# A change to a kernel

A Trainium2 kernel in Tile for eight cores. Each change is traced through the code before it is run; then its result is given, and at the end why.

## The inputs

From the reference program:

~~~python
kernel_name = 'mk_conv_preact_d2_conv_nchw512_d53f94'
~~~

The reference program's inputs, by name, type and shape, before any split over the cores:

~~~text
x: bfloat16 [2, 512, 64, 64]
L0_conv_ln_w: bfloat16 [512]
L0_conv_ln_b: bfloat16 [512]
L0_conv_in_proj_w: bfloat16 [2048, 512]
L0_conv_conv_w: bfloat16 [1024, 4]
L0_conv_conv_b: bfloat16 [1024]
L0_conv_x_proj_w: bfloat16 [64, 1024]
L0_conv_dt_proj_w: bfloat16 [1024, 32]
L0_conv_dt_proj_b: bfloat16 [1024]
L0_conv_A_log: bfloat16 [1024, 16]
L0_conv_D_skip: bfloat16 [1024]
L0_conv_out_proj_w: bfloat16 [512, 1024]
L1_conv_w_qkv: bfloat16 [1536, 512]
L1_conv_w_out: bfloat16 [512, 512]
L1_conv_b_out: bfloat16 [512]
~~~

## The kernel

This version passes the check below. Parts that the changes do not touch are left out, as marked.

~~~python
import concourse.bass as bass
import concourse.tile as tile
from contextlib import ExitStack
from concourse import mybir
from concourse.kernels.custom_comms.mesh import (
    tile_mesh_allgather_device,
    tile_mesh_alltoall_device,
)
BF = mybir.dt.bfloat16
F32 = mybir.dt.float32
H16 = mybir.dt.float16
ALU = mybir.AluOpType
AF = mybir.ActivationFunctionType
AX = mybir.AxisListType
RG = [list(range(8))]
L = 4096
T = 512
NCH = L // T
N = 16
NP = N // 2
CH = [(0, 1), (1, 2), (3, 2), (5, 2), (7, 1)]
def input_shard_spec():
    return {}
def kernel(tc, ins, outs):
    nc = tc.nc
    PE, V, S, G, SP = nc.tensor, nc.vector, nc.scalar, nc.gpsimd, nc.sync
    with tc.manual_schedule(engines={mybir.EngineType.Activation}):
        body(tc, nc, PE, V, S, G, SP, ins, outs)
def body(tc, nc, PE, V, S, G, SP, ins, outs):
    out = outs[0]
    x = ins["x"]
    pid = nc.sync.partition_id()
    bidx = pid // 4
    d0 = (pid % 4) * 256
    pidv = nc.vector.partition_id()
    b4 = (pidv // 4) * 4
    def P0(n):
        return ins["L0_conv_" + n]
    def P1(n):
        return ins["L1_conv_" + n]
    with ExitStack() as top:
        cst = top.enter_context(tc.sbuf_pool(name="cst", bufs=1))
        misc = top.enter_context(tc.psum_pool(name="misc", bufs=2))
        dram = top.enter_context(tc.tile_pool(name="dram", bufs=2, space=bass.MemoryType.DRAM))
        alt = {"pool": None, "i": 0}
        def mps(shape, dt=F32):
            if alt["pool"] is not None:
                alt["i"] += 1
                if alt["i"] % 2:
                    return alt["pool"].tile(shape, dt, tag=alt["tag"], name="m")
            return misc.tile(shape, dt, tag="m", name="m")
        def ctile(shape, dt, name):
            return cst.tile(shape, dt, name=name)
        def rsqrt_eps(dst, src, tmp, eps):
            S.activation(tmp, src, AF.Ln, bias=eps)
            S.activation(dst, tmp, AF.Exp, scale=-0.5)
        def lnexp():
            S.preload_act_table_set("natural_log_exp_and_others")
        lnexp()
        late = {}
        bo = ctile([128, 4], F32, "bo")
        eps5 = ctile([128, 1], F32, "eps5")
        ident = ctile([128, 128], BF, "ident")
        identh = ctile([128, 128], H16, "identh")
        gm = ctile([128, 128], F32, "gm")
        lp = top.enter_context(tc.sbuf_pool(name="late", bufs=1, side="right"))
        x2 = lp.tile([128, 4, 2, T], BF, name="x2")
        pro_st = ExitStack()
        pro = pro_st.enter_context(tc.sbuf_pool(name="pro", bufs=1, side="right"))
        with ExitStack() as ph1:
            big = ph1.enter_context(tc.sbuf_pool(name="big", bufs=1))
            ck = ph1.enter_context(tc.sbuf_pool(name="ck", bufs=2))
            wk = ph1.enter_context(tc.sbuf_pool(name="wk", bufs=3))
            scs = ExitStack()
# ... lines 75 to 77 left out
            ddr = ph1.enter_context(tc.tile_pool(name="ddr", bufs=1, space=bass.MemoryType.DRAM))
            alt["pool"] = psb
            alt["tag"] = "bp"
            def bt(shape, dt, name):
                return big.tile(shape, dt, name=name)
            xst = [ck.tile([128, 4, T], BF, name="xst", tag="xq", bufs=3) for _ in range(2)]
            xsv = x[bass.ds(bidx, 1), :, bass.ds((pid % 4) * 16, 16), :].rearrange("b (g p) h w -> p (b g) (h w)", p=128)
            for i in range(2):
                for hf in range(2):
                    SP.dma_start(out=xst[i][:, 2 * hf:2 * hf + 2, :], in_=xsv[:, 2 * hf:2 * hf + 2, i * T:(i + 1) * T])
            xv = x[bass.ds(bidx, 1), :, :, :].rearrange("b (g p) h w -> p (b g) (h w)", p=128)
            state = {p: {} for p in range(NCH)}
            st_c = {c: {} for c in range(len(CH))}
            def load(p):
                xc = ck.tile([128, 4, T], BF, name="xc")
                SP.dma_start(out=xc[:], in_=xv[:, :, p * T:(p + 1) * T])
                state[p]["xc"] = xc
            wsrc = ck.tile([128, 4, 512], BF, name="wsrc", tag="xq", bufs=3)
            SP.dma_start(out=wsrc[:, 0:2, :],
                         in_=P0("in_proj_w")[bass.ds(d0, 256), :].rearrange("(k p) c -> p k c", p=128))
            SP.dma_start(out=wsrc[:, 2:4, :],
                         in_=P0("in_proj_w")[bass.ds(d0 + 1024, 256), :].rearrange("(k p) c -> p k c", p=128))
            load(0)
            V.memset(eps5[:], 1e-5)
            V.memset(ident[:], 1.0)
            G.affine_select(out=ident[:], in_=ident[:], pattern=[[-1, 128]], compare_op=ALU.is_equal,
                            fill=0.0, base=0, channel_multiplier=1)
            V.tensor_copy(identh[:], ident[:])
            V.memset(gm[:], 1.0 / 16.0)
            G.affine_select(out=gm[:], in_=gm[:], pattern=[[-16, 8], [0, 16]], compare_op=ALU.is_ge,
                            fill=0.0, base=0, channel_multiplier=1)
            G.affine_select(out=gm[:], in_=gm[:], pattern=[[16, 8], [0, 16]], compare_op=ALU.is_ge,
                            fill=0.0, base=15, channel_multiplier=-1)
            o512 = pro.tile([128, 128], F32, name="o512")
            V.memset(o512[:], 1.0 / 512.0)
            onesh = bt([128, 128], H16, "onesh")
            V.memset(onesh[:], 1.0)
            def loadvec(src, shape, name):
                t = bt(shape, BF, name + "_b")
                SP.dma_start(out=t[:], in_=src)
                f = bt(shape, F32, name)
                V.tensor_copy(f[:], t[:])
                return t, f
# ... lines 121 to 124 left out
            wxp = pro.tile([64, 256], BF, name="wxp")
            SP.dma_start(out=wxp[:], in_=P0("x_proj_w")[:, bass.ds(d0, 256)])
            wdt = pro.tile([128, 2, 128], BF, name="wdt")
# ... lines 128 to 138 left out
            zt = sc.tile([128, 2, 8, 128], H16, name="zt", tag="dg", bufs=8)
            V.memset(zt[:], 0.0)
            dgd = []
            for j in range(NP):
                d_ = ddr.tile([128 * 2049], H16, name=f"dgd{j}")
# ... lines 144 to 146 left out
            bst1 = pro.tile([128, 3, 2, 6], F32, name="bst1")
            mv1 = pro.tile([128, 3, 2], F32, name="mv1")
            junk = psb.tile([128, T], F32, name="junk", tag="bp")
# ... lines 150 to 164 left out
            sta1 = pro.tile([128, 8, 8], F32, name="sta1")
            tile_mesh_allgather_device(tc, sta1[:], stq[:].rearrange("p a b -> p (a b)"), "R p f -> S p R f", replica_groups=RG)
            def transpose_to(dst_list, src_list, eng):
                ps = mps([128, 128 * len(src_list)], BF)
                for i, s_ in enumerate(src_list):
                    PE.transpose(ps[0:s_.shape[1], i * 128:i * 128 + s_.shape[0]], s_, ident[0:s_.shape[0], 0:s_.shape[0]])
                for dst, sl in dst_list:
                    if eng == "v":
                        V.tensor_copy(dst, ps[sl])
                    else:
                        S.activation(dst, ps[sl], AF.Copy)
            wT = pro.tile([128, 4, 512], BF, name="wT")
# ... lines 177 to 185 left out
            A = alog
# ... lines 187 to 200 left out
            def square(p, eng):
                xq = ck.tile([128, 4, T], BF, name="xq", tag="xq", bufs=3)
                xc = state[p]["xc"]
                if eng == "v":
                    V.tensor_mul(xq[:], xc[:], xc[:])
                else:
                    S.activation(xq[:], xc[:], AF.Square)
                state[p]["xq"] = xq
# ... lines 209 to 259 left out
            def ln_a(p):
                xc, xq = state[p]["xc"], state[p]["xq"]
                ps = mps([128, 4, 3])
                for tb in range(4):
                    for cb in range(4):
                        PE.matmul(ps[:, tb, 0:2], xc[:, cb, tb * 128:(tb + 1) * 128], scc[:, cb, 0:2], start=cb == 0, stop=cb == 3)
                    for cb in range(4):
                        PE.matmul(ps[:, tb, 2:3], xq[:, cb, tb * 128:(tb + 1) * 128], scc[:, cb, 2:3], start=cb == 0, stop=cb == 3)
                state[p]["lps"] = ps
            def ln_d(p):
                ps = state[p]["lps"]
                ts = wk.tile([128, 4, 4], F32, name="ts", bufs=2)
                mu, e2, nv = ts[:, 0, :], ts[:, 1, :], ts[:, 2, :]
                V.tensor_reduce(out=e2, in_=ps[:, :, 1:3], axis=AX.X, op=ALU.add)
                V.tensor_scalar(mu, ps[:, :, 0], O12[:, 0:1], None, ALU.add)
                V.scalar_tensor_tensor(nv, mu, -1.0, mu, ALU.mult, ALU.mult)
                V.scalar_tensor_tensor(nv, e2, O12[:, 1:2], nv, ALU.add, ALU.add)
                V.tensor_scalar(nv, nv, 0.0, None, ALU.max)
                state[p]["ts"] = ts
            def ln_b(p):
                ts = state[p]["ts"]
                mu, nv, r = ts[:, 0, :], ts[:, 2, :], ts[:, 3, :]
                S.activation(nv, nv, AF.Ln, bias=eps5[:])
                S.activation(r, nv, AF.Exp, scale=-0.5, bias=lsb[:])
            def ln_e(p):
                ts = state[p]["ts"]
                mu, r = ts[:, 0, :], ts[:, 3, :]
                rr2 = wk.tile([128, 4, 2], H16, name="rr2", bufs=2)
                V.tensor_mul(rr2[:, :, 0], mu, r)
                V.tensor_copy(rr2[:, :, 1], r)
                dgr = wk.tile([128, 4, 128], H16, name="dgr", bufs=2)
                for tb in range(4):
                    V.tensor_scalar(dgr[:, tb, :], identh[:], r[:, tb:tb + 1], None, ALU.mult)
                state[p].update(rr2=rr2, dgr=dgr)
            def ln_c(p):
                rr2, dgr = state[p]["rr2"], state[p]["dgr"]
                rp = mps([128, T])
                PE.matmul(rp[:], onesh[:], dgr[:].rearrange("p a b -> p (a b)"), start=True, stop=True)
                rwp = mps([2, T])
                for tb in range(4):
                    PE.matmul(rwp[:, tb * 128:(tb + 1) * 128], rr2[:, tb, :], identh[:], start=True, stop=True)
                def e():
                    rb = ck.tile([128, T], H16, name="rb", bufs=2)
                    S.activation(rb[:], rp[:], AF.Copy)
                    rw = ck.tile([2, T], H16, name="rw", bufs=2)
                    S.activation(rw[:], rwp[:], AF.Copy)
                    state[p].update(rb=rb, rw=rw)
                return e
            def mkxr(p):
                xr = ck.tile([128, 4, T], H16, name="xr", tag="xq", bufs=3)
                V.tensor_tensor(xr[:], state[p]["xc"][:], state[p]["rb"][:].unsqueeze(1).to_broadcast([128, 4, T]), ALU.mult)
                state[p].update(xr=xr)
            def inproj(p, o):
                s_ = state[p]
                q = mps([128, T])
                for cb in range(4):
                    PE.matmul(q[:], wTs[:, cb, o * 128:(o + 1) * 128], s_["xr"][:, cb, :], start=cb == 0, stop=False)
                PE.matmul(q[:], c12[:, o * 128:(o + 1) * 128], s_["rw"][:], start=False, stop=True)
                return q
            def cstart(c):
                s_ = st_c[c]
                s_["xs"] = ck.tile([128, 2, 2 * T], H16, name="xs")
                s_["zs"] = ck.tile([128, 2, 2 * T], H16, name="zs")
            ev = {}
            def mkxin(p):
                xi = ck.tile([128, 2, T + 3], H16, name="xin")
                if p == 0:
                    V.memset(xi[:, :, 0:3], 0.0)
                else:
                    S.activation(xi[:, :, 0:3], state[p - 1]["xin"][:, :, T:T + 3], AF.Copy)
                state[p]["xin"] = xi
            def xin(p, o):
                q = inproj(p, o)
                return lambda: S.activation(state[p]["xin"][:, o, 3:3 + T], q[:], AF.Identity, bias=c3[:, o:o + 1])
            def zin(c, i, k):
                q = inproj(CH[c][0] + i, 2 + k)
                return lambda: S.activation(st_c[c]["zs"][:, k, i * T:(i + 1) * T], q[:], AF.Identity, bias=c3[:, 2 + k:3 + k])
            def conv(c, i, k, fn=AF.Identity):
                xi = state[CH[c][0] + i]["xin"]
                q = mps([128, T])
                for j in range(4):
                    PE.matmul(q[:], cdg[:, k, j, :], xi[:, k, j:j + T], start=j == 0, stop=j == 3)
                return lambda: S.activation(st_c[c]["xs"][:, k, i * T:(i + 1) * T], q[:], fn, bias=cb_[:, k:k + 1])
            def silu_x(c):
                W = CH[c][1] * T
                for k in range(2):
                    t_ = st_c[c]["xs"]
                    S.activation(t_[:, k, 0:W], t_[:, k, 0:W], AF.Silu)
            def silu_z(c):
                W = CH[c][1] * T
                for k in range(2):
                    t_ = st_c[c]["zs"]
                    S.activation(t_[:, k, 0:W], t_[:, k, 0:W], AF.Silu)
            def xproj(c, i):
                s_ = st_c[c]
                if i == 0:
                    s_["xd"] = ck.tile([64, 2 * T], H16, name="xd", tag="sm", bufs=2)
                xs = s_["xs"]
                q = mps([64, T])
                for k in range(2):
                    PE.matmul(q[:], wxpT[:, k, :], xs[:, k, i * T:(i + 1) * T], start=k == 0, stop=k == 1)
                def e():
                    S.activation(s_["xd"][:, i * T:(i + 1) * T], q[:], AF.Copy)
                    if i == CH[c][1] - 1:
                        xgather(c)
                return e
            def xgather(c):
                p0, np_ = CH[c]
                s_ = st_c[c]
                agd = dram.tile([8, 64, np_ * T], H16, name=f"agd{np_}")
                tile_mesh_allgather_device(tc, agd[:], s_["xd"][:, 0:np_ * T], "R p c -> S R p c", replica_groups=RG, stream="xd")
                pd = ck.tile([128, 2, 2 * T], H16, name="pd", bufs=1)
                SP.dma_start(out=pd[:, :, 0:np_ * T],
                             in_=agd[bass.ds(bidx * 4, 4), :, :].rearrange("(j r) p c -> (r p) j c", j=2))
                s_.update(pd=pd)
            def bmm(c):
                np_ = CH[c][1]
                s_ = st_c[c]
                pd = s_["pd"]
                q = mps([128, 8, N])
                for tb in range(4 * np_):
                    for j in range(2):
                        PE.matmul(q[:, tb, :], pd[:, j, tb * 128:(tb + 1) * 128], selB[:], start=j == 0, stop=j == 1)
                s_["bT"] = ck.tile([128, 8, N], H16, name="bT", bufs=1)
                return lambda: S.activation(s_["bT"][:, 0:4 * np_, :], q[:, 0:4 * np_, :], AF.Copy)
            def cmm(c, i):
                np_ = CH[c][1]
                s_ = st_c[c]
                pd = s_["pd"]
                if i == 0:
                    s_["cc"] = ck.tile([N, 2 * T], BF, name="cc", tag="sm", bufs=2)
                q = mps([N, T])
                for j in range(2):
                    PE.matmul(q[:], selC[:], pd[:, j, i * T:(i + 1) * T], start=j == 0, stop=j == 1)
                def e():
                    S.activation(s_["cc"][:, i * T:(i + 1) * T], q[:], AF.Copy)
                    if i == np_ - 1:
                        s_["cd"] = dram.tile([N, 2 * T], BF, name="cd")
                        SP.dma_start(out=s_["cd"][:, 0:np_ * T], in_=s_["cc"][:, 0:np_ * T])
                return e
            def dtmm(c, k, i, fn=AF.Identity):
                s_ = st_c[c]
                if i == 0:
                    s_.setdefault("delta", []).append(ck.tile([128, 2 * T], F32, name="delta", bufs=3))
                q = mps([128, T])
                for j in range(2):
                    PE.matmul(q[:], wdtT[:, k, :], s_["pd"][:, j, i * T:(i + 1) * T], start=j == 0, stop=j == 1)
                return lambda: S.activation(s_["delta"][k][:, i * T:(i + 1) * T], q[:], fn, bias=dtb[:, k:k + 1])
            def splus(c):
                W = CH[c][1] * T
                for k in range(2):
                    d_ = st_c[c]["delta"][k]
                    S.activation(d_[:, 0:W], d_[:, 0:W], AF.Softplus)
                lnexp()
            def mkdu(c, k):
                s_ = st_c[c]
                W = CH[c][1] * T
                du = ck.tile([128, 2 * T], H16, name="du", tag="sm", bufs=2)
                V.tensor_mul(du[:, 0:W], s_["delta"][k][:, 0:W], s_["xs"][:, k, 0:W])
                s_.setdefault("du", []).append(du)
            def mkduT(c, k):
                s_ = st_c[c]
                np_ = CH[c][1]
                du = s_["du"][k]
                pt = mps([128, 8, 128], H16)
                for tb in range(4 * np_):
                    PE.transpose(pt[:, tb, :], du[:, tb * 128:(tb + 1) * 128], identh[:])
                def e():
                    duT = ck.tile([128, 8, 128], H16, name="duT", bufs=3)
                    S.activation(duT[:, 0:4 * np_, :], pt[:, 0:4 * np_, :], AF.Copy)
                    s_.setdefault("duT", []).append(duT)
                return e
            def bcl(c, j, direct=False):
                p0, np_ = CH[c]
                s_ = st_c[c]
                W = np_ * T
                tb = 4 * np_
                dg = sc.tile([128, 2, 8, 128], H16, name="dg", bufs=8)
                if direct:
                    for i in range(2):
                        n = 2 * j + i
                        G.affine_select(out=dg[:, i, 0:tb, :], in_=s_["bT"][:, 0:tb, n:n + 1].to_broadcast([128, tb, 128]),
                                        pattern=[[0, tb], [1, 128]], compare_op=ALU.is_equal, fill=0.0, base=0,
                                        channel_multiplier=-1)
                else:
                    dv = dgd[j][:].rearrange("(p f) -> p f", f=2049)[:, 0:2048].rearrange("p (i t f) -> p i t f", i=2, f=128)[:, :, 0:tb, 0]
                    for i in range(2):
                        SP.dma_start(out=dv[:, i, :], in_=s_["bT"][:, 0:tb, 2 * j + i])
                cbc = sc.tile([128, 2, 2 * T], BF, name="cbc", bufs=8)
                SP.dma_start(out=cbc[:, :, 0:W], in_=s_["cd"][2 * j:2 * j + 2, 0:W].partition_broadcast(128))
                if not direct:
                    rv = dgd[j][0:128 * 2048].rearrange("(p i t f) -> p i t f", i=2, f=128, t=8)
                    SP.dma_start(out=dg[:, :, 0:tb, :], in_=rv[:, :, 0:tb, :])
                s_.setdefault("dg", []).append(dg)
                s_.setdefault("cbc", []).append(cbc)
            pend = []
            ys = {}
            def flush():
                c, k, n, g_ = pend.pop(0)
                np_ = CH[c][1]
                if n == 0:
                    ys[c, k] = y = psy.tile([128, 2 * T], F32, name="y")
                    for i in range(np_):
                        PE.matmul(y[:, i * T:(i + 1) * T], ddg[:, k, :], st_c[c]["xs"][:, k, i * T:(i + 1) * T], start=True, stop=False)
                y = ys[c, k]
                for i in range(np_):
                    PE.matmul(y[:, i * T:(i + 1) * T], ident[:], g_[:, i * T:(i + 1) * T], start=False, stop=n == N - 1)
                if n == N - 1:
                    gate(c, k)
            def gate(c, k):
                np_ = CH[c][1]
                s_ = st_c[c]
                W = np_ * T
                yg = ck.tile([128, 2, T], BF, name="yg")
                V.tensor_mul(yg[:, 0:np_, :], ys[c, k][:, 0:W].rearrange("p (i t) -> p i t", t=T),
                             s_["zs"][:, k, 0:W].rearrange("p (i t) -> p i t", t=T))
                ya = ck.tile([128, 8, np_, 64], BF, name=f"ya{np_}")
                tile_mesh_alltoall_device(tc, ya[:], yg[:, 0:np_, :], "R p k (S f) -> S p R k f", replica_groups=RG, stream="ya")
                s_.setdefault("ya", []).append(ya)
            def main(c, hooks):
                np_ = CH[c][1]
                s_ = st_c[c]
                W = np_ * T
                for st in range(2 * N):
# ... lines 484 to 486 left out
                    if n % 2 == 0:
                        hp = sc.tile([128, 2, 2 * T], BF, name="hp", bufs=2)
                    dg = s_["dg"][n // 2]
                    bp = psb.tile([128, 2 * T], F32, name="bp", tag="bp")
                    for tb in range(4 * np_):
                        PE.matmul(bp[:, tb * 128:(tb + 1) * 128], s_["duT"][k][:, tb, :], dg[:, n % 2, tb, :],
                                  start=True, stop=True)
                    if len(pend) >= 3:
                        flush()
                    a = sc.tile([128, 2 * T], F32, name="a", bufs=4)
                    S.activation(a[:, 0:W], s_["delta"][k][:, 0:W], AF.Exp, scale=A[:, k, n:n + 1])
                    h = hp[:, n % 2, 0:W]
                    V.tensor_tensor_scan(h, a[:, 0:W], bp[:, 0:W], hlast[:, k, n:n + 1], ALU.mult, ALU.add)
                    g = sc.tile([128, 2 * T], BF, name="g", bufs=4)
                    G.tensor_tensor(g[:, 0:W], h, s_["cbc"][n // 2][:, n % 2, 0:W], ALU.mult)
                    pend.append((c, k, n, g))
                    if n % 2 == 1:
                        G.tensor_copy(hlast[:, k, n - 1:n + 1], hp[:, :, W - 1])
            def xoload(c):
                p0, np_ = CH[c]
                xo = ck.tile([128, 4, 2, 2, 64], BF, name="xo", bufs=1)
                for g_ in range(4):
                    for b in range(2):
                        SP.dma_start(out=xo[:, g_, b, 0:np_, :],
                                     in_=x[b, g_ * 128:(g_ + 1) * 128, :, :].rearrange("p (c s) w -> p c s w", s=8)[:, p0:p0 + np_, bass.ds(pid, 1), :]
                                     .rearrange("p c s w -> p c (s w)"))
                st_c[c]["xo"] = xo
            def post(c, b):
                p0, np_ = CH[c]
                ya, xo = st_c[c]["ya"], st_c[c]["xo"]
                woT = late["woT"]
                W = np_ * 64
                p = mps([128, 4, 128])
                for o in range(4):
                    for i in range(8):
                        k, r = i // 4, i % 4
                        PE.matmul(p[:, o, 0:W], woT[:, 2 * r + k, o * 128:(o + 1) * 128],
                                  ya[k][:, 4 * b + r, :, :].rearrange("p i f -> p (i f)"),
                                  start=i == 0, stop=i == 7)
                return lambda: V.tensor_add(x2[:, :, b, p0 * 64:p0 * 64 + W], p[:, :, 0:W],
                                            xo[:, :, b, 0:np_, :].rearrange("p g i f -> p g (i f)"))
            def open_late():
                alt["pool"] = None
                pro_st.close()
                lq = ph1.enter_context(tc.sbuf_pool(name="lq", bufs=1, side="right", reuse_waits="tile"))
                late["woT"] = lq.tile([128, 8, 512], BF, name="woT")
            def wload(hf):
                late["ws", hf] = ck.tile([128, 4, 512], BF, name="ws", tag="xq", bufs=3)
                SP.dma_start(out=late["ws", hf][:], in_=P0("out_proj_w")[:, hf * 512:(hf + 1) * 512].rearrange("(o p) c -> p o c", p=128))
            def wtr(i):
                ps = mps([128, 512], BF)
                for o in range(4):
                    PE.transpose(ps[:, o * 128:(o + 1) * 128], late["ws", i // 4][:, o, i % 4 * 128:(i % 4 + 1) * 128], ident[:])
                return lambda: S.activation(late["woT"][:, i, :], ps[:], AF.Copy)
            def w2load(j):
                ws = ck.tile([128, 4, 512], BF, name="w2s", tag="xc")
                w_ = P1("w_qkv")[j * 512:(j + 1) * 512, :] if j < 3 else P1("w_out")[:, :]
                SP.dma_start(out=ws[:], in_=w_.rearrange("(o p) c -> p o c", p=128))
                late["w2s", j] = ws
            def w2tr(j, cb):
                if cb == 0:
                    late["w2", j] = ck.tile([128, 4, 512], H16, name="w2T", tag="xq", bufs=3) if j < 3 else \
                        ck.tile([128, 4, 512], H16, name="w2T", tag="pd", bufs=1)
                ps = mps([128, 512], BF)
                for o in range(4):
                    PE.transpose(ps[:, o * 128:(o + 1) * 128], late["w2s", j][:, o, cb * 128:(cb + 1) * 128], ident[:])
                return lambda: S.activation(late["w2", j][:, cb, :], ps[:], AF.Copy)
            def phase2():
                w2 = ph1.enter_context(tc.sbuf_pool(name="w2", bufs=1, reuse_waits="tile"))
                ps2 = ph1.enter_context(tc.psum_pool(name="ps2", bufs=6))
                late["w2p"] = w2
                def qps(shape, dt=F32):
                    return ps2.tile(shape, dt, tag="m2", name="m2")
                def wt(shape, dt, name):
                    return w2.tile(shape, dt, name=name)
                bst = wt([128, 4, 2, 2, 6], F32, "bst")
                c7 = CH[-1][0] * 64
                for g_ in range(4):
                    for b in range(2):
                        V.bn_stats(bst[:, g_, b, 0, :], x2[:, g_, b, 0:c7])
                xoload(NC_ - 1)
                for b in range(2):
                    now(post(NC_ - 1, b))
                mv = wt([128, 2, 4, 2], F32, "mv")
                for b in range(2):
                    for g_ in range(4):
                        V.bn_stats(bst[:, g_, b, 1, :], x2[:, g_, b, c7:T])
                        V.bn_aggr(mv[:, b, g_, :], bst[:, g_, b, :, :])
                mvf = mv[:].rearrange("p b g s -> p (b g) s")
                sq = wt([128, 8], F32, "sq")
                V.tensor_mul(sq[:], mvf[:, :, 0], mvf[:, :, 0])
                st2 = wt([128, 2, 8], F32, "st2")
                V.tensor_copy(st2[:, 0, :], mvf[:, :, 0])
                V.tensor_add(st2[:, 1, :], mvf[:, :, 1], sq[:])
                sta = wt([128, 8, 16], F32, "sta")
                tile_mesh_allgather_device(tc, sta[:], st2[:].rearrange("p a b -> p (a b)"), "R p f -> S p R f", replica_groups=RG)
                gp = qps([128, 16])
                for r_ in range(8):
                    PE.matmul(gp[:], gm[:], sta[:, r_, :], start=r_ == 0, stop=r_ == 7)
                mE2 = wt([128, 16], F32, "mE2")
                V.tensor_scalar(mE2[:], gp[:], 1.0 / 8, None, ALU.mult)
                q2 = wt([128, 8], F32, "q2")
                V.tensor_mul(q2[:], mE2[:, 0:8], mE2[:, 0:8])
                V.tensor_sub(q2[:], mE2[:, 8:16], q2[:])
                V.tensor_scalar(q2[:], q2[:], 0.0, None, ALU.max)
                s2 = wt([128, 8], F32, "s2")
                rsqrt_eps(s2[:], q2[:], q2[:], eps5[:])
                o2 = wt([128, 8], F32, "o2")
                V.scalar_tensor_tensor(o2[:], mE2[:, 0:8], -1.0, s2[:], ALU.mult, ALU.mult)
                xn = wt([128, 8, T], H16, "xn")
                wq, wk_, wv, wo2T = (late["w2", j] for j in range(4))
                for b in range(2):
                    for g_ in range(4):
                        i = b * 4 + g_
                        V.tensor_scalar(xn[:, i, :], x2[:, g_, b, :], s2[:, i:i + 1], o2[:, i:i + 1], ALU.mult, ALU.add)
                mx = wt([128, 8], F32, "mx")
                nmx = wt([128, 8], F32, "nmx")
                ek = w2.tile([128, 8, T], H16, name="ek", tag="t1")
                ssum = wt([128, 8], F32, "ssum")
                for i in range(8):
                    b, o = i // 4, i % 4
                    p = qps([128, T])
                    for cb in range(4):
                        PE.matmul(p[:], wk_[:, cb, o * 128:(o + 1) * 128], xn[:, b * 4 + cb, :], start=cb == 0, stop=cb == 3)
                    V.tensor_reduce(out=mx[:, i:i + 1], in_=p[:], axis=AX.X, op=ALU.max)
                    V.tensor_scalar(nmx[:, i:i + 1], mx[:, i:i + 1], -1.0, None, ALU.mult)
                    S.activation(ek[:, i, :], p[:], AF.Exp, bias=nmx[:, i:i + 1], accum_out=ssum[:, i:i + 1])
                mxa = wt([128, 8, 8], F32, "mxa")
                tile_mesh_allgather_device(tc, mxa[:], mx[:], "R p f -> S p R f", replica_groups=RG)
                vT = wt([128, 2, 4, 512], H16, "vT")
                for b in range(2):
                    for tb in range(4):
                        p = qps([128, 512])
                        for cb in range(4):
                            PE.matmul(p[:], xn[:, b * 4 + cb, tb * 128:(tb + 1) * 128], wv[:, cb, :], start=cb == 0, stop=cb == 3)
                        V.tensor_copy(vT[:, b, tb, :], p[:])
                ekT = w2.tile([128, 2, 4, 512], H16, name="ekT", tag="t2")
                for b in range(2):
                    for tb in range(4):
                        pt = qps([128, 4, 128], H16)
                        for o in range(4):
                            PE.transpose(pt[:, o, :], ek[:, b * 4 + o, tb * 128:(tb + 1) * 128], identh[:])
                        S.activation(ekT[:, b, tb, :], pt[:].rearrange("p a b -> p (a b)"), AF.Copy)
                gmx = wt([128, 8], F32, "gmx")
                V.tensor_reduce(out=gmx[:], in_=mxa[:].rearrange("p r f -> p f r"), axis=AX.X, op=ALU.max)
                V.tensor_sub(gmx[:], mx[:], gmx[:])
                wgt = wt([128, 8], F32, "wgt")
                S.activation(wgt[:], gmx[:], AF.Exp)
                V.tensor_mul(ssum[:], ssum[:], wgt[:])
                ssa = wt([128, 8, 8], F32, "ssa")
                tile_mesh_allgather_device(tc, ssa[:], ssum[:], "R p f -> S p R f", replica_groups=RG)
                cx = wt([128, 8, 64], BF, "cx")
                for b in range(2):
                    p = qps([128, 4, 128])
                    for o in range(4):
                        for tb in range(4):
                            PE.matmul(p[:, o, :], ekT[:, b, tb, o * 128:(o + 1) * 128], vT[:, b, tb, o * 128:(o + 1) * 128],
                                      start=tb == 0, stop=tb == 3)
                    for h in range(2):
                        ps_ = slice(h * 64, h * 64 + 64)
                        V.tensor_tensor(cx[ps_, b * 4:b * 4 + 4, :], p[ps_, :, h * 64:h * 64 + 64],
                                        wgt[ps_, b * 4:b * 4 + 4].unsqueeze(2).to_broadcast([64, 4, 64]), ALU.mult)
                cxa = wt([128, 8, 512], BF, "cxa")
                tile_mesh_allgather_device(tc, cxa[:], cx[:].rearrange("p a b -> p (a b)"), "R p f -> S p R f", replica_groups=RG)
                qs = wt([128, 8, T], H16, "qs")
                for i in range(8):
                    b, o = i // 4, i % 4
                    p = qps([128, T])
                    for cb in range(4):
                        PE.matmul(p[:], wq[:, cb, o * 128:(o + 1) * 128], xn[:, b * 4 + cb, :], start=cb == 0, stop=cb == 3)
                    S.activation(qs[:, i, :], p[:], AF.Copy)
                rs = wt([128, 8], F32, "rs")
                V.tensor_reduce(out=rs[:], in_=ssa[:].rearrange("p r f -> p f r"), axis=AX.X, op=ALU.add)
                V.reciprocal(rs[:], rs[:])
                bd = wt([128, 8, 128], BF, "bd")
                G.memset(bd[:], 0.0)
                p = qps([128, 8, 64])
                for r_ in range(8):
                    PE.matmul(p[:].rearrange("p a b -> p (a b)"), ident[:], cxa[:, r_, :], start=r_ == 0, stop=r_ == 7)
                for h in range(2):
                    ps_ = slice(h * 64, h * 64 + 64)
                    V.tensor_tensor(bd[ps_, :, h * 64:h * 64 + 64], p[ps_, :, :],
                                    rs[ps_, :].unsqueeze(2).to_broadcast([64, 8, 64]), ALU.mult)
                oh = w2.tile([128, 8, T], H16, name="oh", tag="t1")
                yf = w2.tile([128, 8, T], BF, name="yf", tag="t2")
                for b in range(2):
                    for o in range(4):
                        i = b * 4 + o
                        p = qps([128, T])
                        PE.matmul(p[:], bd[:, i, :], qs[:, i, :], start=True, stop=True)
                        S.activation(oh[:, i, :], p[:], AF.Copy)
                    for o in range(4):
                        i = b * 4 + o
                        p = qps([128, T])
                        for cb in range(4):
                            PE.matmul(p[:], wo2T[:, cb, o * 128:(o + 1) * 128], oh[:, b * 4 + cb, :], start=cb == 0, stop=cb == 3)
                        V.scalar_tensor_tensor(yf[:, i, :], p[:], bo[:, o:o + 1], x2[:, o, b, :], ALU.add, ALU.add)
                        finish(b, o, yf[:, i, :])
            def finish(b, o, y_):
                fin = late["w2p"].tile([128, NCH, 8, 64], BF, name="fin", bufs=4)
                tile_mesh_allgather_device(tc, fin[:], y_.rearrange("p (c f) -> p c f", f=64), "R p c f -> S p c R f", replica_groups=RG)
                SP.dma_start(out=ov[:, o, b, :], in_=fin[:].rearrange("p c r f -> p (c r f)"))
            ov = out[:, :, :, :].rearrange("b (g p) h w -> p g b (h w)", p=128)
            def now(f):
                f()
            ln_a(0)
            ln_d(0)
            wscale()
            ln_b(0)
            ln_e(0)
            now(ln_c(0))
            mkxr(0)
            cstart(0)
            mkxin(0)
# ... lines 701 to 725 left out
            for k in range(2):
                mkdu(0, k)
                now(mkduT(0, k))
                if k == 0:
                    bcl(0, 0, True)
                    bcl(0, 1, True)
            for j in range(2, NP):
                bcl(0, j)
            open_late()
            NC_ = len(CH)
            with tc.manual_schedule(engines={mybir.EngineType.PE, mybir.EngineType.DVE}):
                for c in range(NC_):
                    hooks, first = {}, {}
                    def at(s_, f, *a):
                        hooks.setdefault(s_, []).append(lambda: f(*a))
                    def unit(s_, f, *a, lag=1):
                        box = []
                        hooks.setdefault(s_, []).append(lambda: box.append(f(*a)))
                        first.setdefault(s_ + lag, []).append(lambda: box[0]())
                    d, e = c + 1, c + 2
                    if d < NC_:
                        q0, nq = CH[d]
                        w = 3 if c == 0 else 0
                        at(3, cstart, d)
                        for i in range(nq):
# ... lines 751 to 764 left out
                        for j in range(NP):
                            at(22 + w if j else 21 + w, bcl, d, j)
                        for k in range(2):
                            for i in range(nq):
# ... lines 769 to 774 left out
                    if e < NC_:
                        r0, nr = CH[e]
                        for i in range(nr):
                            r_ = r0 + i
                            at(2 + i, load, r_)
                            at(8 + 10 * i, square, r_, "s")
                            at(17 + 3 * i, ln_a, r_)
# ... lines 782 to 816 left out
~~~

## The check

Each version is built for the chip and then run in the instruction-level simulator with its race detector on. The run must end, and the outputs must be finite and agree with the reference within bounds. A version can fail by a data race, a semaphore race, a deadlock, NaN or inf, wrong values, a read of memory that it has not written, or a refusal by the build. The simulator fills memory that was never written with NaN and refuses most reads of bytes that still belong to an earlier tile. Tile gives a tile its slot at its first write; tiles of one tag take their slots in the order in which the code first writes them, while other ready work may be reordered; a deadlock over slots is found when the kernel is built.

## Change 1, to the kernel above

~~~diff
--- before.py
+++ after.py
@@ -2,6 +2,7 @@
 import concourse.tile as tile
 from contextlib import ExitStack
 from concourse import mybir
+from concourse.libnrt import PhysicalAddress, get_dma_mask_from_physical, logical_to_physical_core_id
 from concourse.kernels.custom_comms.mesh import (
     tile_mesh_allgather_device,
     tile_mesh_alltoall_device,
@@ -13,6 +14,9 @@
 AF = mybir.ActivationFunctionType
 AX = mybir.AxisListType
 RG = [list(range(8))]
+def rank_on_chip(arm, rank):
+    base = arm.logical - arm.logical % 8
+    return logical_to_physical_core_id(base + rank, arm.node_id_4)
 L = 4096
 T = 512
 NCH = L // T
@@ -318,8 +322,8 @@
                 return q
             def cstart(c):
                 s_ = st_c[c]
-                s_["xs"] = ck.tile([128, 2, 2 * T], H16, name="xs")
-                s_["zs"] = ck.tile([128, 2, 2 * T], H16, name="zs")
+                s_["xs"] = ck.tile([128, 2, 2 * T], H16, name="xs", tag="xs")
+                s_["zs"] = ck.tile([128, 2, 2 * T], H16, name="zs", tag="zs")
             ev = {}
             def mkxin(p):
                 xi = ck.tile([128, 2, T + 3], H16, name="xin")
@@ -400,7 +404,7 @@
             def dtmm(c, k, i, fn=AF.Identity):
                 s_ = st_c[c]
                 if i == 0:
-                    s_.setdefault("delta", []).append(ck.tile([128, 2 * T], F32, name="delta", bufs=3))
+                    s_.setdefault("delta", []).append(ck.tile([128, 2 * T], F32, name="delta", tag="delta", bufs=3))
                 q = mps([128, T])
                 for j in range(2):
                     PE.matmul(q[:], wdtT[:, k, :], s_["pd"][:, j, i * T:(i + 1) * T], start=j == 0, stop=j == 1)
@@ -593,7 +597,7 @@
                 rsqrt_eps(s2[:], q2[:], q2[:], eps5[:])
                 o2 = wt([128, 8], F32, "o2")
                 V.scalar_tensor_tensor(o2[:], mE2[:, 0:8], -1.0, s2[:], ALU.mult, ALU.mult)
-                xn = wt([128, 8, T], H16, "xn")
+                xn = w2.tile([128, 8, T], H16, name="xn", tag="t3")
                 wq, wk_, wv, wo2T = (late["w2", j] for j in range(4))
                 for b in range(2):
                     for g_ in range(4):
@@ -601,7 +605,7 @@
                         V.tensor_scalar(xn[:, i, :], x2[:, g_, b, :], s2[:, i:i + 1], o2[:, i:i + 1], ALU.mult, ALU.add)
                 mx = wt([128, 8], F32, "mx")
                 nmx = wt([128, 8], F32, "nmx")
-                ek = w2.tile([128, 8, T], H16, name="ek", tag="t1")
+                ek = [ck.tile([128, 4, T], H16, name="ek", tag="delta", bufs=3) for _ in range(2)]
                 ssum = wt([128, 8], F32, "ssum")
                 for i in range(8):
                     b, o = i // 4, i % 4
@@ -610,22 +614,22 @@
                         PE.matmul(p[:], wk_[:, cb, o * 128:(o + 1) * 128], xn[:, b * 4 + cb, :], start=cb == 0, stop=cb == 3)
                     V.tensor_reduce(out=mx[:, i:i + 1], in_=p[:], axis=AX.X, op=ALU.max)
                     V.tensor_scalar(nmx[:, i:i + 1], mx[:, i:i + 1], -1.0, None, ALU.mult)
-                    S.activation(ek[:, i, :], p[:], AF.Exp, bias=nmx[:, i:i + 1], accum_out=ssum[:, i:i + 1])
+                    S.activation(ek[b][:, o, :], p[:], AF.Exp, bias=nmx[:, i:i + 1], accum_out=ssum[:, i:i + 1])
                 mxa = wt([128, 8, 8], F32, "mxa")
                 tile_mesh_allgather_device(tc, mxa[:], mx[:], "R p f -> S p R f", replica_groups=RG)
-                vT = wt([128, 2, 4, 512], H16, "vT")
+                vT = [ck.tile([128, 4, T], H16, name="vT", tag="xs") for _ in range(2)]
                 for b in range(2):
                     for tb in range(4):
                         p = qps([128, 512])
                         for cb in range(4):
                             PE.matmul(p[:], xn[:, b * 4 + cb, tb * 128:(tb + 1) * 128], wv[:, cb, :], start=cb == 0, stop=cb == 3)
-                        V.tensor_copy(vT[:, b, tb, :], p[:])
+                        V.tensor_copy(vT[b][:, tb, :], p[:])
                 ekT = w2.tile([128, 2, 4, 512], H16, name="ekT", tag="t2")
                 for b in range(2):
                     for tb in range(4):
                         pt = qps([128, 4, 128], H16)
                         for o in range(4):
-                            PE.transpose(pt[:, o, :], ek[:, b * 4 + o, tb * 128:(tb + 1) * 128], identh[:])
+                            PE.transpose(pt[:, o, :], ek[b][:, o, tb * 128:(tb + 1) * 128], identh[:])
                         S.activation(ekT[:, b, tb, :], pt[:].rearrange("p a b -> p (a b)"), AF.Copy)
                 gmx = wt([128, 8], F32, "gmx")
                 V.tensor_reduce(out=gmx[:], in_=mxa[:].rearrange("p r f -> p f r"), axis=AX.X, op=ALU.max)
@@ -640,7 +644,7 @@
                     p = qps([128, 4, 128])
                     for o in range(4):
                         for tb in range(4):
-                            PE.matmul(p[:, o, :], ekT[:, b, tb, o * 128:(o + 1) * 128], vT[:, b, tb, o * 128:(o + 1) * 128],
+                            PE.matmul(p[:, o, :], ekT[:, b, tb, o * 128:(o + 1) * 128], vT[b][:, tb, o * 128:(o + 1) * 128],
                                       start=tb == 0, stop=tb == 3)
                     for h in range(2):
                         ps_ = slice(h * 64, h * 64 + 64)
@@ -648,13 +652,13 @@
                                         wgt[ps_, b * 4:b * 4 + 4].unsqueeze(2).to_broadcast([64, 4, 64]), ALU.mult)
                 cxa = wt([128, 8, 512], BF, "cxa")
                 tile_mesh_allgather_device(tc, cxa[:], cx[:].rearrange("p a b -> p (a b)"), "R p f -> S p R f", replica_groups=RG)
-                qs = wt([128, 8, T], H16, "qs")
+                qs = [ck.tile([128, 4, T], H16, name="qs", tag="zs") for _ in range(2)]
                 for i in range(8):
                     b, o = i // 4, i % 4
                     p = qps([128, T])
                     for cb in range(4):
                         PE.matmul(p[:], wq[:, cb, o * 128:(o + 1) * 128], xn[:, b * 4 + cb, :], start=cb == 0, stop=cb == 3)
-                    S.activation(qs[:, i, :], p[:], AF.Copy)
+                    S.activation(qs[b][:, o, :], p[:], AF.Copy)
                 rs = wt([128, 8], F32, "rs")
                 V.tensor_reduce(out=rs[:], in_=ssa[:].rearrange("p r f -> p f r"), axis=AX.X, op=ALU.add)
                 V.reciprocal(rs[:], rs[:])
@@ -667,13 +671,14 @@
                     ps_ = slice(h * 64, h * 64 + 64)
                     V.tensor_tensor(bd[ps_, :, h * 64:h * 64 + 64], p[ps_, :, :],
                                     rs[ps_, :].unsqueeze(2).to_broadcast([64, 8, 64]), ALU.mult)
-                oh = w2.tile([128, 8, T], H16, name="oh", tag="t1")
+                fin = [wt([128, 8, T], BF, f"fin{i}") for i in range(8)]
+                oh = w2.tile([128, 8, T], H16, name="oh", tag="t3")
                 yf = w2.tile([128, 8, T], BF, name="yf", tag="t2")
                 for b in range(2):
                     for o in range(4):
                         i = b * 4 + o
                         p = qps([128, T])
-                        PE.matmul(p[:], bd[:, i, :], qs[:, i, :], start=True, stop=True)
+                        PE.matmul(p[:], bd[:, i, :], qs[b][:, o, :], start=True, stop=True)
                         S.activation(oh[:, i, :], p[:], AF.Copy)
                     for o in range(4):
                         i = b * 4 + o
@@ -681,11 +686,26 @@
                         for cb in range(4):
                             PE.matmul(p[:], wo2T[:, cb, o * 128:(o + 1) * 128], oh[:, b * 4 + cb, :], start=cb == 0, stop=cb == 3)
                         V.scalar_tensor_tensor(yf[:, i, :], p[:], bo[:, o:o + 1], x2[:, o, b, :], ALU.add, ALU.add)
-                        finish(b, o, yf[:, i, :])
-            def finish(b, o, y_):
-                fin = late["w2p"].tile([128, NCH, 8, 64], BF, name="fin", bufs=4)
-                tile_mesh_allgather_device(tc, fin[:], y_.rearrange("p (c f) -> p c f", f=64), "R p c f -> S p c R f", replica_groups=RG)
-                SP.dma_start(out=ov[:, o, b, :], in_=fin[:].rearrange("p c r f -> p (c r f)"))
+                with tc.collective(replica_groups=RG, shared_outs=[f_[:] for f_ in fin], sems=8) as cc:
+                    for arm in tc.SwitchCoreId([mybir.EngineType.Pool]):
+                        me = arm.logical % 8
+                        dst = rank_on_chip(arm, 0)
+                        pa = PhysicalAddress.from_phys(dst, node_id=arm.node_id_4)
+                        for i in range(8):
+                            if me:
+                                cc.remote_dma(fin[i][:, me, :], yf[:, i, :], remote_sem=cc.sems[i], pid=pa.pnc, routing_id=pa.rid,
+                                              dma_engine_mask=get_dma_mask_from_physical(int(arm) % 128, dst))
+                            else:
+                                if i == 0:
+                                    cc.wait_entry_barrier(synchronizes=[f_[:] for f_ in fin])
+                                inc = sum(bin(get_dma_mask_from_physical(rank_on_chip(arm, q), dst)).count("1") for q in range(1, 8))
+                                cc.wait_inc(cc.sems[i], inc, acquire=[fin[i][:]])
+                for i in range(8):
+                    b, o = i // 4, i % 4
+                    od = ov[:, o, b, :].rearrange("p (c r f) -> p r c f", r=8, f=64)
+                    SP.dma_start(out=od[:, 0], in_=yf[:, i, :].rearrange("p (c f) -> p c f", f=64))
+                    for r_ in range(1, 8):
+                        SP.dma_start(out=od[:, r_], in_=fin[i][:, r_, :].rearrange("p (c f) -> p c f", f=64))
             ov = out[:, :, :, :].rearrange("b (g p) h w -> p g b (h w)", p=128)
             def now(f):
                 f()
~~~

### Trace

1. The diff, hunk by hunk.
   - Imports: adds `PhysicalAddress`, `get_dma_mask_from_physical`, `logical_to_physical_core_id`.
   - `rank_on_chip`: helper mapping a rank to a physical core.
   - `cstart`: explicit tags `"xs"` and `"zs"` in `ck`.
   - `dtmm`: explicit tag `"delta"`, bufs=3.
   - `xn`: moves to tag `t3` of `w2`.
   - `ek`: two `[128, 4, T]` tiles in `ck` tag `delta`, with its write and transpose indices following.
   - `vT`: two tiles in tag `xs`; its copy and matmul follow.
   - `qs`: two tiles in tag `zs`; its write and read follow.
   - `fin`: eight `w2` tiles `fin0`..`fin7`, replacing four rotating slots; `oh` moves to tag `t3`.
   - `finish` and its eight mesh all-gathers go. A `tc.collective` with eight semaphores takes their place, followed by 64 output DMAs, eight per `i`.

2. Do the borrowed slots fit? A delta tile is 2 * 512 fp32, or 4096 bytes per partition, and an `ek` half is 4 * 512 fp16, also 4096 bytes. An `xs` or `zs` tile is 2 * 1024 * 2 = 4096 bytes, equal to a `vT` or `qs` half. No slot grows, and two live halves fit the two slots of `xs` and `zs` and the three of `delta`.

3. Can the borrowed slots deadlock? Old `delta` readers are the `Exp` in `main` and `mkdu`. Old `xs` readers include the `n == 0` matmul of `flush`; the old `zs` reader is `gate`. All serve the chunks, and phase 2 needs their results through `ya` and `post`. In each tag half 0 is written before half 1 (`b, o = i // 4, i % 4`). No old reader depends on a new tile. The tail that calls `phase2` is left out, so its exact place is not judged; the printed data flow shows no cycle.

4. Indices: i=0 gives `ek[0][:, 0, :]`, i=4 gives `ek[1][:, 0, :]`, i=7 gives `ek[1][:, 3, :]`. The transpose reads `ek[b][:, o, ...]` for the same b and o. `vT[b][:, tb, :]` is written and read with matching b and tb, and `qs[b][:, o, :]` likewise. Values are unchanged here.

5. Does `oh` overwrite a live `xn` in the single `t3` slot? `xn` is last read by the `wq` matmuls. Those feed `qs`, and `oh` is written from matmuls on `qs`. `oh`'s slot can be released before its first write, and no `xn` reader needs `oh`. `yf` in `t2` follows `ekT`, whose last readers are the `cx` matmuls; `bd`, built through `cxa`, depends on them. Both reuses are closed by data flow.

6. Space: one `fin` is 8 * 512 * 2 = 8192 bytes. Eight take 64 KiB where four took 32 KiB. `t1` (8 KiB), `vT` (8 KiB) and `qs` (8 KiB) leave `w2`; `xn` merely changes tag. Net growth is 8 KiB. The total cannot be formed from the printed allocations, so no refusal follows.

7. Collective, sender side. On the arm with me=1, i=0..7 sends `yf[:, i, :]`, 512 bf16 per partition, to `fin[i][:, 1, :]` on `dst`. me=4 writes row 4 and me=7 writes row 7. `dst = rank_on_chip(arm, 0)` in every arm. Each sender therefore targets rank 0 and nobody else; writes from different ranks fall in disjoint rows.

8. Semaphores on rank 0: `inc` adds the popcounts of the masks from ranks 1..7 to `dst`, and `cc.wait_inc(cc.sems[i], inc, acquire=[fin[i][:]])` waits for that sum. Each i has its own semaphore, so later payloads cannot fill an earlier count. The sender's mask uses `int(arm) % 128`, while the receiver uses `rank_on_chip(arm, q)`; both are meant as the sender's physical core. Whether the two encodings match rests on the library functions, and no printed line contradicts it.

9. Is rank 0's `fin` ready before a sender writes? Only the `else` arm calls `wait_entry_barrier`, at i == 0. `shared_outs` names all eight tiles, and the builder may place the senders' ready wait inside `remote_dma`. The printed lines do not settle that, so it remains a possible fault, not an established one.

10. Rank 0's output: `od` views the columns as (c r f) and reorders them to p r c f. Row 0 comes from `yf` and rows 1..7 from `fin[i][:, r_, :]`. The old path filled `fin` as `p c R f` and stored it as (c r f), with column c*512 + r*64 + f. The new path gives the same column. For i=7, b=1 and o=3 match `y_` in the old `finish`. Rank 0 is right in value, and `acquire=[fin[i][:]]` is meant to order its reads.

11. What do ranks 1..7 read in the same store loop? The loop is outside `SwitchCoreId` and has no test on `me`, so every core executes `SP.dma_start(out=od[:, r_], in_=fin[i][:, r_, :]...)` for r_=1..7. On rank 3, i=0, r_=1 this reads 512 bf16 per partition of rank 3's own `fin0`. Who wrote them? Step 7 shows every remote write going to rank 0. The `if me` branch writes nothing locally and calls no `wait_inc`. No memset touches `fin`. The removed `finish` had filled `fin` on every core through the all-gather, and that writer is gone.

12. Could the declaration supply the bytes? `shared_outs` can give Tile an accessor and thus a slot, but it carries no data on ranks 1..7. The local bytes either were never written or come from an earlier tile, since `w2` is opened only in phase 2. All 56 `fin` reads on each of seven ranks have this defect, on any schedule. The `od[:, 0]` store on those ranks also places the rank's own `yf` in rank 0's columns, so their outputs are wrong as well.

13. Could those ranks' outputs not matter? The code computes a complete result only on rank 0, and the check's text does not say which core's output is compared. Even if only rank 0 counts, the DMA reads on the other ranks still happen, and the check fails a read of memory the version has not written. This escape needs both rank-0-only comparison and tolerance of those reads.

14. New operands: the remote copies are SBUF to SBUF and the stores SBUF to DRAM. The Trainium skill's PSUM page forbids DMA access to PSUM; none of these touches it. The last dimension of each store is 64 contiguous bf16, which is a matter of speed.

15. Weighing: the slot borrowing closes, rank 0's gather looks right, and the sender barrier is only possible trouble. The unguarded `fin` reads on ranks 1..7 occur on every schedule. The forecast is a refused read of unwritten or stale SBUF, with NaN output as its consequence if the copy itself is let through. The main uncertainty is whether the check disregards the non-root cores.

Verdict before the run: it reads memory that it has not written, or goes out of bounds (chance of passing: 30 in 100).

### Result

The version read memory that it had not written, or went out of bounds.

~~~text
concourse.bass_interp.WorkerFailure: Worker process crashed during simulation: 5 (exit code 1), 8 (exit code 1)
Worker 5 raised RuntimeError: Attempt to read data for sbuf tensor fin0_5365 (id: 741) accessed memory that's potentially conflicting with
- dg_3193 (line 441, id: 449)
- dg_4100 (line 441, id: 574)
~~~

## Trying a fix

Step 11 found this fault. On workers 5 and 8 the refused read is of fin0_5365 (id 741), whose bytes still belong to dg_3193 (id 449) and dg_4100 (id 574). Only rank 0 receives rows, so only rank 0 may run the stores.

~~~diff
--- before.py
+++ after.py
@@ -701,10 +701,12 @@
                                 inc = sum(bin(get_dma_mask_from_physical(rank_on_chip(arm, q), dst)).count("1") for q in range(1, 8))
                                 cc.wait_inc(cc.sems[i], inc, acquire=[fin[i][:]])
-                for i in range(8):
-                    b, o = i // 4, i % 4
-                    od = ov[:, o, b, :].rearrange("p (c r f) -> p r c f", r=8, f=64)
-                    SP.dma_start(out=od[:, 0], in_=yf[:, i, :].rearrange("p (c f) -> p c f", f=64))
-                    for r_ in range(1, 8):
-                        SP.dma_start(out=od[:, r_], in_=fin[i][:, r_, :].rearrange("p (c f) -> p c f", f=64))
+                for arm in tc.SwitchCoreId([mybir.EngineType.SP]):
+                    if arm.logical % 8 == 0:
+                        for i in range(8):
+                            b, o = i // 4, i % 4
+                            od = ov[:, o, b, :].rearrange("p (c r f) -> p r c f", r=8, f=64)
+                            SP.dma_start(out=od[:, 0], in_=yf[:, i, :].rearrange("p (c f) -> p c f", f=64))
+                            for r_ in range(1, 8):
+                                SP.dma_start(out=od[:, r_], in_=fin[i][:, r_, :].rearrange("p (c f) -> p c f", f=64))
             ov = out[:, :, :, :].rearrange("b (g p) h w -> p g b (h w)", p=128)
             def now(f):
~~~

Ranks 1 to 7 no longer read any fin tile, while rank 0 still stores its yf and the seven rows covered by the announced counts. The new risks are that outputs of the other ranks may be compared, that a switch on SP may be refused, and that an unordered remote write, hidden so far, may show. The comparison of outputs weighs most. Chance of passing: 57 in 100.

The patched version passed the check.

The pass confirms that, with the stores on rank 0 alone, the refused read is gone, and that the other ranks' missing outputs do not fail this check; it was not run on a chip. The patch cures the fault for the check. It gives up those ranks' stores, and their outputs were wrong before. The try's "On workers 5 and 8 the refused read" is too wide: the names and ids belong to "Worker 5 raised"; for worker 8 only exit code 1 is printed.

## Why change 1 failed

The rule comes from the check's text: most reads of bytes that still belong to an earlier tile are refused, and the stores' reads of `fin` are among them. It holds on every core that runs the read, whether or not that core's result is wanted.

Before the change, `finish` protected these lines: its all-gather wrote `fin` on every core before the store on that core read it. `cc.wait_inc(..., acquire=[fin[i][:]])` orders later reads after a count but brings no bytes to a rank that nobody sends to.

On a chip (not run) ranks 1 to 7 of the failing version would copy stale bytes into their own outputs, leaving rank 0's result alone.

On a chip. Only the checker objects to this; by the code and the pages no harm to the result on a chip follows (not run).

The trace in hindsight. Step 11 decided it, with step 7 behind it; of step 12's two branches, bytes that "come from an earlier tile" is the one that the message shows.

Step 3 is false in "the old `zs` reader is `gate`": `silu_z` reads `zs` in place too. Its `delta` list likewise omits `splus`. Neither touches the result. Step 8 is also wrong that `cc.wait_inc` "waits for that sum": the call here only declares the count, and the core's later reads and writes of `fin[i]`, the buffer in `acquire=`, are among what waits for it.

Step 13's doubt is settled for this check: in the patched version ranks 1 to 7 run none of the final stores and it passes, yet the stray read alone failed. Step 9's sender-barrier doubt rested on unprinted builder behaviour; the patched version keeps the same root-only `wait_entry_barrier` and passed in the simulator. Step 15's NaN consequence was a guess; the message names only `dg` bytes.

To carry over. When an all-gather is replaced by pushes to one root, check every later read that all cores still execute: on each non-root core, name what writes those bytes there, be it an instruction of that core or a peer's remote write. A declared wait or a shared buffer supplies none.
